# A change to a kernel

A Trainium2 kernel in raw Bass. Each change is traced through the code before it is run; then its result is given, and at the end why.

## The inputs

From the reference program:

~~~python
kernel_name = 'mk_seq_postln_d1_jaxref_r8_e421c1'
~~~

The reference program's inputs, by name, type and shape:

~~~text
L0_attn_x: float32 [4, 256, 512]
L0_attn_wq: float32 [512, 512]
L0_attn_wk: float32 [512, 512]
L0_attn_wv: float32 [512, 512]
L0_attn_wo: float32 [512, 512]
L0_ffn_w_gate: float32 [1376, 512]
L0_ffn_w_up: float32 [1376, 512]
L0_ffn_w_down: float32 [512, 1376]
~~~

## The kernel

This version passes the check below. Parts that the changes do not touch are left out, as marked.

~~~python
import concourse.bass as bass
from concourse import mybir
from contextlib import ExitStack
F32 = mybir.dt.float32
F32R = mybir.dt.float32r
# ... lines 6 to 12 stand in the diff
NI = -(-INTER // P)
NT = T // P
NTT = B * NT
NC = C // P
SW = 3 * P
BIG = 1.0e30
HUGE = 3.0e38
SLOT = 8 * D
SROWS = 6 * D
QPAIR = 2
OCT = 8
PAIRS = H // QPAIR
OCTS = H // OCT
NP = B * PAIRS
NO = B * OCTS
NQ = NP // 2
MROWS = SROWS + 2 * OCT
# ... lines 30 to 37 left out
HALF = 512
NHALF = B * T // HALF
K_ID = 0
K_MASK = K_ID + P
K_ROT = K_MASK + 2 * P
# ... lines 43 to 77 stand in the diff
    with ctx:
        def sb(name, shape, dt, where=ctx):
            return where.enter_context(nc.sbuf_tensor(name, shape, dt))
        K = sb("K", [P, NK], F32)
        ident = K[:, K_ID:K_ID + P]
        Y03 = sb("Y03", [P, 4 * C], F32)
        XH, XR, XL = [None] * 2, [None] * 2, [None] * 2
        with ExitStack() as phy:
            XH[1] = sb("XH1", [P, NC, T], F32R, phy)
            with ExitStack() as phx:
                XR[1] = sb("XR1", [P, NC, T], F32, phx)
# ... lines 89 to 95 left out
        WQH = sb("WQH", [P, 3, NC, C], F32R, ph1)
        WQL = sb("WQL", [P, 3, NC, C], F32R, ph1)
        XH[0] = sb("XH0", [P, NC, T], F32R, ph1)
        with ExitStack() as phx:
            XR[0] = sb("XR0", [P, NC, T], F32, phx)
        XL[0] = sb("XL0", [P, NC, T], F32R, ph1)
# ... lines 102 to 104 left out
        QT = [sb(f"QT{o}", [P, 2, OCT, T], BF16, ph1) for o in range(OCTS)]
        with ExitStack() as ph0:
            w_raw = sb("w_raw", [P, 4, NC, C], F32, ph0)
        PTS = sb("PTS", [P, R_PTS, SW], F32, ph1)
        OT = sb("OT", [P, H // 4, T], F32, ph1)
# ... lines 110 to 112 left out
        V = sb("V", [P, 2, NT, H, 32], F32, ph1)
        WOH = sb("WOH", [P, NC, C], F32R, ph1)
        WOL = sb("WOL", [P, NC, C], F32R, ph1)
        RES = sb("RES", [P, NT, C], F32, ph1)
        MT = sb("MT", [P, 2, T], BF16, ph1)
        MP = sb("MP", [P, 2, NT, 2, OCT], BF16, ph1)
        nb = sb("nb", [P, 2, NT, OCT], F32, ph1)
        identb = sb("identb", [P, NT, P], BF16, ph1)
        maskb = sb("maskb", [P, NT, P], BF16, ph1)
        SM = sb("SM", [P, 2, SW], F32, ph1)
# ... lines 123 to 126 left out
        with ExitStack() as ph3:
            d_sb = sb("d_sb", [P, 2, C], F32, ph3)
            d_c = sb("d_c", [P, 2, C], F32, ph3)
            d_a = sb("d_a", [P, 2, C], F32, ph3)
            d_s = sb("d_s", [P, 2, C], F32, ph3)
            d_n = sb("d_n", [P, 2, 2, C], F32, ph3)
            z = sb("z", [P, 2, C], F32, ph3)
            o = sb("o", [P, 2, C], F32, ph3)
        NS = 4
        GH = sb("GH", [P, NS, 2 * NC * P], F32R)
        GL = sb("GL", [P, NS, 2 * NC * P], F32R)
# ... lines 138 to 144 stand in the diff
        f_s = sb("f_s", [P, HALF], F32)
        f_n = sb("f_n", [P, 2, HALF], F32)
        wd_raw = sb("wd_raw", [P, 2, C], F32)
        YH.append(sb("YH1", [P, NC, HALF], F32R))
        YL.append(sb("YL1", [P, NC, HALF], F32R))
        IQ = sb("IQ", [P, NI * B * T], F32R)
        DH = sb("DH", [P, NI, C], F32R)
        DL = sb("DL", [P, NI, C], F32R)
        bank = [ctx.enter_context(nc.psum_tensor(f"bank{i}", [P, 512], F32)) for i in range(4)]
        s_pair = ctx.enter_context(nc.psum_tensor("s_pair", [P, 2, 512], F32))
        st_pair = ctx.enter_context(nc.psum_tensor("st_pair", [P, 2, 512], F32))
# ... lines 156 to 164 stand in the diff
        S = {n: ctx.enter_context(nc.semaphore("s_" + n)) for n in names}
        block = ctx.enter_context(nc.Block())
        def wait(eng, name, value):
            if not (isinstance(value, int) and value <= 0):
                eng.wait_ge(S[name], value)
# ... lines 170 to 172 left out
        def rotated(m, half):
            heads = slice(half * (H // 2), (half + 1) * (H // 2))
            return RQ[:, m, :].rearrange("p (h o d) -> p h o d", o=1, d=D)[:, heads, :, :]
# ... lines 176 to 200 stand in the diff
                wait(sp, "wd_lo", i - 1)
                sp.dma_start(wd_raw[:, slot, :], wd[bass.ds(i, 1)].rearrange("o p n -> p (o n)")).then_inc(S[f"wd_in{slot}"], 16)
            for c in range(NC):
                sp.dma_start(XR[0][:, c, :], xT[0, c * P:(c + 1) * P]).then_inc(S[f"x_in{c}"], 16)
            for u in range(NC, len(UNITS)):
                w, c, n = UNITS[u]
                sp.dma_start(w_raw[:, w, c:c + n, :], wqkvo[w, c * P:(c + n) * P].rearrange("(c p) n -> p c n", p=P)).then_inc(S[f"w_in{u}"], 16)
                if u == NC + 1:
# ... lines 209 to 241 stand in the diff
            load_wd(2, 0)
            load_wd(3, 1)
            with sp.Fori(NS + 2, NI - 1, 2) as i:
# ... lines 245 to 250 left out
            for t in range(NTT):
                sp.wait_ge(S["z_out"], t + 1)
                sp.dma_start(out[t * P:(t + 1) * P, :], o[:, t % 2, :]).then_inc(S[f"stored{t % 2}"], 16)
            for r in range(2):
                sp.wait_ge(S[f"stored{r}"], 16 * NTT // 2)
        @block.gpsimd
        def _(pool):
            for i in range(2):
                nc.gpsimd.memset(V[:, i, :, :, :], 0.0).then_inc(S["v_init"], 1)
                pool.wait_ge(S["v_init"], 2 * i + 1)
                nc.gpsimd.memset(V[:, i, :, :, D:D + 1], 1.0).then_inc(S["v_init"], 1)
            def split_gu(i, raw, slot):
                pool.wait_ge(S["gu_hi"], i + 1)
                nc.gpsimd.tensor_tensor(GL[:, slot, :], gu_raw[:, raw, :], GH[:, slot, :].bitcast(F32), ALU.subtract).then_inc(S["gu_lo"], 1)
            def split_wd(i, slot):
                pool.wait_ge(S["wd_hi"], i + 1)
                at = bass.ds(i, 1)
                nc.gpsimd.tensor_tensor(DL[:, at, :].rearrange("p o n -> p (o n)"), wd_raw[:, slot, :],
                                        DH[:, at, :].rearrange("p o n -> p (o n)").bitcast(F32), ALU.subtract).then_inc(S["wd_lo"], 1)
            def x_lo(n):
                pool.wait_ge(S["xh"], n)
                nc.gpsimd.tensor_tensor(XL[n % 2][:, :, :], XR[n % 2][:, :, :], XH[n % 2][:, :, :].bitcast(F32), ALU.subtract).then_inc(S["xl"], 1)
            def rest(n, half, m):
                pool.wait_ge(S["hi"], n * 8 + half * 4 + m + 1)
                nc.gpsimd.tensor_tensor(rotated(m, half), rotated(m, half), slots(n, m, half, slice(PIECE1, PIECE1 + 1)), ALU.subtract).then_inc(S["rest"], 1)
# ... lines 276 to 293 stand in the diff
                    for m in {9: [0, 1], 10: [2], 11: [3]}.get(s, []):
# ... lines 295 to 304 stand in the diff
            split_wd(0, 0)
            split_wd(1, 1)
            split_gu(4, 0, 0)
# ... lines 308 to 321 left out
        def _(act):
            def w_hi(u):
                w, c, n = UNITS[u]
                act.wait_ge(S[f"w_in{u}"], 16)
                nc.scalar.activation(WQH[:, w, c:c + n, :] if w < 3 else WOH[:, c:c + n, :], w_raw[:, w, c:c + n, :], ACT.Copy).then_inc(S["w_hi"], 1)
            def x_hi_first(c):
                act.wait_ge(S[f"x_in{c}"], 16)
# ... lines 329 to 344 stand in the diff
            def first_piece(n, half, m):
                act.wait_ge(S["rope"], n * 4 + m + 1)
                for i in range(2):
                    wait(act, f"stk{i}" if half else f"stk{2 + i}", 64 * (n + half))
                at = (Q_AT, K_AT)[m // NT][0]
                nc.scalar.activation(slots(n, m, half, at), rotated(m, half).broadcast_to((P, H // 2, 3, D)), ACT.Copy).then_inc(S["hi"], 1)
            def second_piece(n, half, m):
                act.wait_ge(S["rest"], n * 8 + half * 4 + m + 1)
                at = (Q_AT, K_AT)[m // NT][1]
                nc.scalar.activation(slots(n, m, half, at), rotated(m, half).broadcast_to((P, H // 2, 2, D)), ACT.Copy).then_inc(S["mid"], 1)
# ... lines 355 to 361 stand in the diff
                u = 2 * p % R_PTS
                nc.scalar.activation(PTS[:, u:u + 2, :], st_pair[:, :, 0:SW], ACT.Exp, scale=-1.0).then_inc(S["pr"], 1)
            def pv_out(q):
                act.wait_ge(S["pv"], q + 1)
                n, g = divmod(q, H // 4)
                wait(act, "ob", n * 4 - (NT if g < H // 8 else 0))
                nc.scalar.activation(OT[:, g, :], bAV[:, 0:T], ACT.Copy).then_inc(S["ot"], 1)
            def chan_hi(n, k):
                act.wait_ge(S["oT"], n * 2 + k + 1)
                wait(act, "yp", n * NT)
                nc.scalar.activation(OH[:, 2 * k:2 * k + 2, :], bTR[:, :].rearrange("p (c t) -> p c t", c=2), ACT.Copy).then_inc(S["oh"], 1)
            def y_hi(t, at):
                half, r = divmod(t, NTT // NHALF)
                act.wait_ge(S["yt"], t + 1)
                nc.scalar.activation(YH[half][:, :, r * P:(r + 1) * P], bank[at][:, :].rearrange("p (c t) -> p c t", c=NC), ACT.Copy).then_inc(S["yh"], 1)
            def evacuate(item):
                kind, n, b, at = item[:4]
# ... lines 379 to 384 left out
                elif kind == "gate":
                    act.wait_ge(S["g_mm"], n + 1)
                    act.wait_ge(S["lo"], 8 * B)
                    nc.scalar.activation(f_sil[:, n, :], bank[at][:, :], ACT.Copy).then_inc(S["gu_out"], 1)
                elif kind == "up":
                    act.wait_ge(S["u_mm"], n + 1)
                    for i in range(OCTS):
                        act.wait_ge(S[f"stk{i}"], 64 * B)
                    nc.scalar.activation(f_v[:, n, :], bank[at][:, :], ACT.Copy).then_inc(S["gu_out"], 1)
            def split_gu(i, raw, slot, used):
                act.wait_ge(S[f"gu_in{raw}"], (i - raw) * 8 + 16)
                wait(act, "u_mm", used)
                nc.scalar.activation(GH[:, slot, :], gu_raw[:, raw, :], ACT.Copy).then_inc(S["gu_hi"], 1)
            def split_wd(i, slot):
                act.wait_ge(S[f"wd_in{slot}"], (i - slot) * 8 + 16)
                nc.scalar.activation(DH[:, bass.ds(i, 1), :].rearrange("p o n -> p (o n)"), wd_raw[:, slot, :], ACT.Copy).then_inc(S["wd_hi"], 1)
            for c in range(NC):
                act.dma_start(w_raw[:, 0, c, :], wqkvo[0, c * P:(c + 1) * P]).then_inc(S[f"w_in{c}"], 16)
            for c in range(NC):
                x_hi_first(c)
                w_hi(c)
            w_hi(4)
            w_hi(5)
            act.wait_ge(S["k_in"], 16)
            for name, dst, at in (("ident", identb, K_ID), ("mask", maskb, K_MASK + P)):
                twice = K[:, at:at + P].rearrange("p (o k) -> p o k", o=1).broadcast_to((P, NT, P))
# ... lines 411 to 429 stand in the diff
                    max_out((g - LAG_M) // 4)
                if LAG_ST <= g < NP + LAG_ST:
# ... lines 432 to 438 stand in the diff
                            second_piece(b, 1, m - 1)
                    if s == 3:
                        second_piece(b, 1, 3)
                if b + 1 < B:
                    for m in {9: [0, 1], 10: [2], 11: [3]}.get(s, []):
                        first_piece(b + 1, 0, m)
                        if m:
                            second_piece(b + 1, 0, m - 1)
                    if s == 11:
                        second_piece(b + 1, 0, 3)
                if b + 2 < B and s == 12:
                    x_hi(b + 2)
                for item in turned(g):
                    if item[0] == "chan":
# ... lines 453 to 465 stand in the diff
                nc.scalar.activation(f_sil[:, slot, :], src, ACT.Silu, scale=1.0 / 128).then_inc(S["sil"], 1)
            def magnitude_and_sign(n):
                act.wait_ge(S["f_clip"], n + 1)
                nc.scalar.activation(f_a[:, :], f_c[:, :], ACT.Abs).then_inc(S["f_abs"], 1)
                nc.scalar.activation(f_s[:, :], f_c[:, :], ACT.Sign).then_inc(S["f_sgn"], 1)
# ... lines 471 to 478 stand in the diff
            magnitude_and_sign(1)
            act.wait_ge(S["y_out"], NTT)
            magnitude_and_sign(2)
# ... lines 482 to 484 left out
            for n in range(NS, 2 * NS):
                silu(n, n % 2)
# ... lines 487 to 504 left out
            for t in range(NTT):
# ... lines 506 to 509 left out
                nc.scalar.activation(d_sb[:, r, :], bD[r][:, :], ACT.Copy, scale=128.0).then_inc(S["d_out"], 1)
# ... lines 511 to 514 left out
        def _(dve):
            def w_lo(u):
                w, c, n = UNITS[u]
                dve.wait_ge(S["w_hi"], u + 1)
                c = slice(c, c + n)
                hi, lo = (WQH[:, w, c, :], WQL[:, w, c, :]) if w < 3 else (WOH[:, c, :], WOL[:, c, :])
                nc.vector.tensor_tensor(lo, w_raw[:, w, c, :], hi.bitcast(F32), ALU.subtract).then_inc(S["w_lo"], 1)
            def rotate(n, m, at):
                a, t = divmod(m, NT)
                dve.wait_ge(S["t1"], n * 4 + m + 1)
                wait(dve, "lo", (n - 1) * 8 + 4 + m + 1)
                cos = K[:, K_ROT + 4 * t + 2 * a:K_ROT + 4 * t + 2 * a + 1]
                src = bank[at][:, :].rearrange("p (h e d) -> p h e d", e=2, d=D // 2)
# ... lines 528 to 533 left out
            def third_piece(n, half, m):
                dve.wait_ge(S["mid"], n * 8 + half * 4 + m + 1)
                at = (Q_AT, K_AT)[m // NT][2]
                nc.vector.tensor_tensor(slots(n, m, half, at), rotated(m, half), slots(n, m, half, slice(PIECE2, PIECE2 + 1)), ALU.subtract).then_inc(S["lo"], 1)
            def maximum(p):
# ... lines 539 to 542 left out
                for half in range(2):
                    for t, cols in ((0, slice(0, P)), (1, slice(P, SW))):
                        above = K[:, K_MASK + P:K_MASK + 2 * P] if t == 0 else K[:, K_MASK:K_MASK + 2 * P]
                        last = nc.vector.tensor_tensor_reduce(out=SM[:, half, cols], in0=s_pair[:, half, cols], in1=above, scale=1.0, scalar=HUGE,
# ... lines 547 to 552 left out
                nc.vector.tensor_scalar(MP[:, r, :, 0, :], nb[:, r, :, :], -1.0, None, ALU.mult).then_inc(S["mp0"], 1)
# ... lines 554 to 556 left out
            def normalise(n, u):
                half, t = divmod(u, NT)
                dve.wait_ge(S["ob"], n * 4 + u + 1)
                src = bTR[:, :].rearrange("p (h d) -> p h d", d=32)
# ... lines 561 to 566 left out
            def chan_lo(n, k):
                dve.wait_ge(S["oh"], n * 2 + k + 1)
                nc.vector.tensor_tensor(OL[:, 2 * k:2 * k + 2, :], bTR[:, :].rearrange("p (c t) -> p c t", c=2),
                                        OH[:, 2 * k:2 * k + 2, :].bitcast(F32), ALU.subtract).then_inc(S["ol"], 1)
            def residual(n, t, at):
                dve.wait_ge(S["xn_in"], n * 16 + 16)
                dve.wait_ge(S["yp"], n * NT + t + 1)
# ... lines 574 to 580 left out
            def layernorm(n, t):
                dve.wait_ge(S["ln_rstd"], n * NT + t + 1)
                nc.vector.tensor_scalar(y_tile(n * NT + t), RES[:, t, :], mv[:, t, 0:1], mv[:, t, 3:4],
                                        ALU.subtract, ALU.mult).then_inc(S["y_out"], 1)
            def y_lo(t, at):
                half, r = divmod(t, NTT // NHALF)
                dve.wait_ge(S["yh"], t + 1)
                nc.vector.tensor_tensor(YL[half][:, :, r * P:(r + 1) * P], bank[at][:, :].rearrange("p (c t) -> p c t", c=NC),
                                        YH[half][:, :, r * P:(r + 1) * P].bitcast(F32), ALU.subtract).then_inc(S["yl"], 1)
            def use(item):
                kind, n, b, at = item[:4]
# ... lines 592 to 602 left out
            nc.vector.memset(strips[:, :, :, SROWS:P], 0.0).then_inc(S["pads"], 1)
            dve.wait_ge(S["pads"], 1)
            own = QS[:, 1, :, :].rearrange("p t (o h k) -> p t o h k", h=OCT, k=P)
            for h in range(OCT):
                last = nc.vector.memset(own[:, :, :, h, SROWS + h:SROWS + h + OCT + 1:OCT], 1.0)
            last.then_inc(S["pads"], 1)
            for c in range(NC):
                dve.wait_ge(S["xh0"], c + 1)
                nc.vector.tensor_tensor(XL[0][:, c, :], XR[0][:, c, :], XH[0][:, c, :].bitcast(F32), ALU.subtract).then_inc(S["xl0"], 1)
                w_lo(c)
            w_lo(4)
            w_lo(5)
# ... lines 615 to 648 stand in the diff
            def whole(src, halves, wholes, sem, count):
                nc.vector.tensor_scalar(halves, src, -QUARTER, TO_HALVES, ALU.add, ALU.add).then_inc(S[sem], 1)
                dve.wait_ge(S[sem], count + 1)
                nc.vector.tensor_scalar(wholes, halves, TO_WHOLES, FROM_WHOLES, ALU.add, ALU.add).then_inc(S[sem], 1)
                dve.wait_ge(S[sem], count + 2)
            def truncate(n, at, v):
# ... lines 655 to 659 left out
                nc.vector.tensor_tensor(IQ[:, bass.ds(at, HALF)], f_n[:, 1, :], f_s[:, :], ALU.mult).then_inc(S["iq"], 1)
            normalise(B - 1, 2)
            silu_up(0, 0, 0)
# ... lines 663 to 672 stand in the diff
                use(item)
            truncate(1, B * T, 1)
            silu_up(3, 1, 3)
            truncate(2, 2 * B * T, 2)
            truncate(3, 3 * B * T, 3)
            for n in range(NS, 2 * NS):
                silu_up(n, n % 2, n % 4)
                truncate(n, (n - NS) * B * T + HALF, n % 4)
# ... lines 681 to 691 left out
            def second_layernorm(t):
# ... lines 693 to 696 left out
                nc.vector.tensor_scalar(o[:, r, :], z[:, r, :], mz[:, r, 0:1], mz[:, r, 3:4], ALU.subtract, ALU.mult).then_inc(S["z_out"], 1)
# ... lines 698 to 716 left out
        def _(pe):
            def product(dst, c, ah, al, bh, bl):
                nc.tensor.matmul(dst, ah, bh, start=(c == 0), stop=False)
                nc.tensor.matmul(dst, ah, bl, start=False, stop=False)
                return nc.tensor.matmul(dst, al, bh, start=False, stop=(c == NC - 1))
            def wait_read(item):
# ... lines 723 to 729 stand in the diff
                if before:
                    wait_read(before[-1])
            def turn_free(item):
                if TURN.index(item):
                    wait_read(TURN[TURN.index(item) - 1])
            def weights_by_y(dst, slot, k, c, half):
                wh, wl = (m[:, slot, :].rearrange("p (k c n) -> p k c n", k=2, c=NC) for m in (GH, GL))
                return product(dst[:, :], c, wh[:, k, c, :], wl[:, k, c, :], YH[half][:, c, :], YL[half][:, c, :])
            def dense(item, c):
                what, n, m, at = item[:4]
                dst = bank[at]
                if c == 0:
                    bank_free(item)
                if what == "proj":
# ... lines 744 to 762 stand in the diff
                    done = "yp"
                elif what in ("gate", "up"):
                    if c == 0:
                        pe.wait_ge(S["gu_lo"], n + 1)
                        pe.wait_ge(S["yl"], NTT // 2)
                    last = weights_by_y(dst, n, what == "up", c, 0)
                    done = "g_mm" if what == "gate" else "u_mm"
                else:
                    pe.wait_ge(S["y_out"], n + 1)
                    for i in range(NC):
                        last = nc.tensor.transpose(dst[:, i * P:(i + 1) * P], y_tile(n)[:, i * P:(i + 1) * P], ident)
                    done = "yt"
                if c == chunks(item) - 1:
                    last.then_inc(S[done], 1)
# ... lines 777 to 789 stand in the diff
                    for g in range(groups):
                        last = nc.tensor.transpose(bTR[:, g * P:(g + 1) * P], OT[:, half * groups + g, t * P:(t + 1) * P], ident)
                    last.then_inc(S["ob"], 1)
                else:
                    pe.wait_ge(S["on"], m * 4 + 2 * (n + 1))
                    for i in range(2):
                        for t in range(NT):
# ... lines 797 to 802 stand in the diff
                if j % 4 == 0:
                    pe.wait_ge(S[f"stk{o}"], 64 * (b + 1))
                wait(pe, "mx", p)
                for half in range(2):
                    q = QT[o][0:SROWS, 0, (2 * j + half) % OCT, :]
                    k = QT[o][0:SROWS, 1, (2 * j + half) % OCT, :]
                    to = s_pair[:, half, :]
                    nc.tensor.matmul(to[:, 0:P], q[:, 0:P], k[:, 0:P], start=True, stop=True)
                    last = nc.tensor.matmul(to[:, P:SW], q[:, P:T], k[:, 0:T], start=True, stop=True)
                last.then_inc(S["sc"], 1)
            def shifted(p):
                b, j = divmod(p, PAIRS)
                g = p // 4
                if p % 4 == 0:
                    pe.wait_ge(S[f"mq{g % 2}"], 16 * (g // 2 + 1))
                wait(pe, "pr", p)
                for half in range(2):
                    q = QT[g % OCTS][0:MROWS, 0, (2 * j + half) % OCT, :]
                    k = QT[g % OCTS][0:MROWS, 1, (2 * j + half) % OCT, :]
                    to = st_pair[:, half, :]
                    nc.tensor.matmul(to[:, 0:T], maskb[:, 0, :], identb[:, :, :], start=True, stop=False)
                    nc.tensor.matmul(to[:, P:T], k[:, P:T], q[:, P:T], start=False, stop=False)
                    nc.tensor.matmul(to[:, 0:P], k[:, 0:P], q[:, 0:P], start=False, stop=True)
                    last = nc.tensor.matmul(to[:, T:SW], k[:, 0:P], q[:, P:T], start=True, stop=True)
                last.then_inc(S["stt"], 1)
# ... lines 828 to 833 stand in the diff
                for key, to, blocks in ((0, slice(0, T), slice(0, 3, 2)), (1, slice(P, T), slice(1, 2))):
                    for r in range(4):
                        h = 4 * g + r
                        probs = PTS[:, h % R_PTS, :].rearrange("p (k q) -> p k q", q=P)[:, blocks, :]
                        last = nc.tensor.matmul(bAV[32 * r:32 * r + 32, to], V[:, b % 2, key, h, :], probs,
                                                start=(key == 0), stop=(key == 1))
                last.then_inc(S["pv"], 1)
            def gate(n, i, slot, half, bank):
                pe.wait_ge(S["gu_lo"], i + 1)
                if not (isinstance(n, int) and n < 4):
                    pe.wait_ge(S["sil"], n - 1)
                for c in range(NC):
                    last = weights_by_y(bG[bank], slot, 0, c, half)
                last.then_inc(S["g_mm"], 1)
            def up(n, slot, half, bank):
                if not (isinstance(n, int) and n < 4):
                    pe.wait_ge(S["uv"], n - 1)
                for c in range(NC):
                    last = weights_by_y(bU[bank], slot, 1, c, half)
                last.then_inc(S["u_mm"], 1)
            pe.wait_ge(S["v_init"], 2)
            for n in (16, 8):
                nc.tensor.matmul(st_pair[:, 0, 0:32 * n], V[:, 0, 0, 0:4, :], V[:, 0, 0, 0:n, :], start=True, stop=True)
            for w in range(2):
# ... lines 858 to 864 stand in the diff
            pe.wait_ge(S["mask"], 1)
            for at in (2, 3):
                wait_read(DENSE[at])
            for g in range(STEPS):
# ... lines 869 to 875 stand in the diff
                    pv((g - LAG_PV) // 2)
                for item in DENSE:
                    k, n = g - item[4], item[5]
                    if item[4] >= 0 and 0 <= k < n:
                        for c in range(chunks(item) * k // n, chunks(item) * (k + 1) // n):
# ... lines 881 to 896 stand in the diff
                    dense(item, c)
            pe.wait_ge(S["yl"], NTT)
            for n in range(NS, 2 * NS):
                gate(n, n - NS, n - NS, 1, n % 2)
                up(n, n - NS, 1, n % 2)
            with pe.Fori(NS, NI - 1, 2) as i:
                for u in range(2):
                    for half in range(NHALF):
                        gate(NHALF * (i + u) + half, i + u, u, half, half)
                        up(NHALF * (i + u) + half, u, half, half)
# ... lines 907 to 909 left out
            for t in range(NTT):
                wait(pe, "d_out", t - 1)
                for i in range(NI):
# ... lines 913 to 922 left out
                    last = nc.tensor.matmul(bD[t % 2][:, :], a, DL[:, i, :], start=False, stop=(i == NI - 1))
                last.then_inc(S["dn"], 1)
def kernel(**inputs):
# ... lines 926 to 948 left out
    for name, v in (("xT", xs.transpose(0, 2, 1)), ("x", xs), ("wqkvo", wqkvo), ("wgu", gu), ("wd", wd), ("consts", k)):
        v = np.ascontiguousarray(v)
        arrays[name] = v
        args.append(nc.dram_tensor(name, v.shape, mybir.dt.from_np(v.dtype), kind="ExternalInput").ap())
    args.append(nc.dram_tensor("out", (B * T, C), F32, kind="ExternalOutput").ap())
# ... lines 954 to 956 left out
~~~

## The check

Each version is built for the chip and then run in the instruction-level simulator with its race detector on. The run must end, and the outputs must be finite and agree with the reference within bounds. A version can fail by a data race, a semaphore race, a deadlock, NaN or inf, wrong values, a read of memory that it has not written, or a refusal by the build. The simulator fills memory that was never written with NaN and refuses most reads of bytes that still belong to an earlier tile.

## Change 1, to the kernel above

~~~diff
--- before.py
+++ after.py
@@ -6,7 +6,6 @@
 BF16 = mybir.dt.bfloat16
 ALU = mybir.AluOpType
 ACT = mybir.ActivationFunctionType
-AX = mybir.AxisListType
 P = 128
 B, T, C, H, D = 4, 256, 512, 32, 16
 INTER = 1376
@@ -43,35 +42,34 @@
 K_HALF = K_ROT + 4 * NT
 NK = K_HALF + 1
 LAG_ST, LAG_PV, LAG_M = 7, 10, 5
+STEPS = NP + LAG_PV - 1
 R_PTS = 8
-DENSE = [("proj", m, 0, (0, 1, 4, 5, 0, 1)[m], -1, 0) for m in range(6)]
+DENSE = [("proj", m, 0, (0, 1, 4, 5, 0, 1)[m], -1, 0) for m in range(6)] + [("proj", 4 + t, 1, t, -1, 0) for t in range(NT)]
 TURN = []
 for b in range(B):
     g = b * PAIRS
+    if b:
+        DENSE += [("outp", 1, b - 2, 1, g, 2)] if b > 1 else []
     if b + 1 < B:
-        DENSE += [("proj", m, b + 1, m % 2, g + 1 + 2 * m, 2) for m in range(6)]
+        DENSE += [("proj", m, b + 1, m % 2, g + 1 + 2 * m, 2) for m in range(6 if b else 4)]
     else:
-        DENSE += [("yt", t, 0, t % 2, g + 1 + t, 1) for t in range(4)]
-        DENSE += [("gate", 0, 0, 0, g + 5, 2), ("up", 0, 0, 1, g + 7, 2), ("gate", 1, 0, 0, g + 9, 2), ("up", 1, 0, 1, g + 11, 2)]
+        DENSE += [("yt", 0, 0, 0, g, 1), ("yt", 1, 0, 1, g + 2, 1), ("yt", 2, 0, 0, g + 3, 1), ("yt", 3, 0, 1, g + 4, 1)]
+        DENSE += [(kind, n, 0, int(kind == "up"), g + 5 + 3 * n + (kind == "up"), 2) for n in range(3) for kind in ("gate", "up")]
     if b:
-        DENSE += [("outp", 0, b - 1, 0, g + 13, 2), ("outp", 1, b - 1, 1, g + 15, 1)]
-    for s in range(PAIRS):
-        if (g + s) >= LAG_M and (g + s - LAG_M) % 4 == 0:
-            TURN.append(("max", 0, (g + s - LAG_M) // 4, g + s))
-        for kind, n, at in (("back", 0, 1), ("back", 1, 2), ("chan", 0, 3), ("back", 2, 9), ("back", 3, 10), ("chan", 1, 11)):
-            if b and s == at:
-                TURN.append((kind, n, b - 1, g + s))
-DENSE += [("yt", 4, 0, 0, NP + 3, 1), ("yt", 5, 0, 1, NP + 4, 1), ("outp", 0, B - 1, 0, NP + 9, 0), ("outp", 1, B - 1, 1, NP + 9, 0),
-          ("yt", 6, 0, 0, NP + 9, 0), ("yt", 7, 0, 1, NP + 9, 0)]
-TURN += [("max", 0, NO - 1, NP + 1), ("back", 0, B - 1, NP + 1), ("back", 1, B - 1, NP + 2), ("chan", 0, B - 1, NP + 3),
-         ("back", 2, B - 1, NP + 9), ("back", 3, B - 1, NP + 9), ("chan", 1, B - 1, NP + 9)]
-STEPS = NP + LAG_PV - 1
+        DENSE += [("outp", 0, b - 1, 0, g + 14, 2)]
+        TURN += [(kind, n, b - 1, g + at) for kind, n, at in (("back", 0, 1), ("back", 1, 3), ("chan", 0, 5), ("back", 2, 9), ("back", 3, 11), ("chan", 1, 13))]
+DENSE += [("outp", 1, B - 2, 1, NP, 2), ("yt", 4, 0, 0, NP + 4, 1), ("yt", 5, 0, 1, NP + 5, 1),
+          ("outp", 0, B - 1, 0, STEPS, 0), ("outp", 1, B - 1, 1, STEPS, 0), ("yt", 6, 0, 0, STEPS, 0), ("yt", 7, 0, 1, STEPS, 0)]
+TURN += [("back", 0, B - 1, NP + 1), ("back", 1, B - 1, NP + 3), ("chan", 0, B - 1, NP + 5),
+         ("back", 2, B - 1, STEPS), ("back", 3, B - 1, STEPS), ("chan", 1, B - 1, STEPS)]
+GU_STEPS = (3 * PAIRS - 1, 3 * PAIRS + 1, 3 * PAIRS + 5, 3 * PAIRS + 7)
+EARLY = 3
 def chunks(item):
     return NC if item[0] in ("proj", "outp", "gate", "up") else 1
 def ended(g):
     return [i for i in DENSE if i[5] and i[4] + i[5] - 1 == g]
 def turned(g):
-    return [i for i in TURN if i[3] == g and i[0] != "max"]
+    return [i for i in TURN if i[3] == g]
 UNITS = [(0, c, 1) for c in range(NC)] + [(w, c, 2) for w in (1, 2, 3) for c in range(0, NC, 2)]
 def layer(nc, xT, x, wqkvo, wgu, wd, consts, out):
     ctx = ExitStack()
@@ -138,7 +136,7 @@
         gu_raw = sb("gu_raw", [P, 2, 2 * NC * P], F32)
         YH = [sb("YH0", [P, NC, HALF], F32R)]
         YL = [sb("YL0", [P, NC, HALF], F32R)]
-        f_sil = sb("f_sil", [P, 2, HALF], F32)
+        f_sil = sb("f_sil", [P, EARLY, HALF], F32)
         f_v = sb("f_v", [P, 4, HALF], F32)
         f_c = sb("f_c", [P, HALF], F32)
         f_a = sb("f_a", [P, HALF], F32)
@@ -156,9 +154,9 @@
         bank += [s_pair[:, 0, :], s_pair[:, 1, :], st_pair[:, 0, :], st_pair[:, 1, :]]
         bAV, bTR = bank[2], bank[3]
         bD, bG, bU = bank[2:4], bank[4:6], bank[6:8]
-        names = """w_in0 w_in1 w_in2 w_in3 w_in4 w_in5 w_in6 w_in7 w_in8 w_in9 k_in x_in0 x_in1 x_in2 x_in3 xh0 xl0 xt_in0 xt_in1 xn_in gu_in0 gu_in1 wd_in0 wd_in1
-                   ident mask pads v_init w_hi w_lo v_lo xh xl
-                   proj t1 rope hi rest mid lo v_sb stk0 stk1 stk2 stk3 sc mx mp0 mp mt_t mt_c mq0 mq1 stt pr pv ot ob rd on oT oh ol yp
+        names = """w_in0 w_in1 w_in2 w_in3 w_in4 w_in5 w_in6 w_in7 w_in8 w_in9 k_in x_in0 x_in1 x_in2 x_in3 xh0 xl0 xl1 xt_in0 xt_in1 xn_in gu_in0 gu_in1 wd_in0 wd_in1
+                   ident mask pads v_init w_hi w_lo xh xl
+                   proj vals t1 rope hi rest mid lo v_sb stk0 stk1 stk2 stk3 sc mx mp0 mp mt_t mt_c mq0 mq1 stt pr pv ot ob rd on oT oh ol yp
                    res ln_dve ln_var ln_rstd y_out yt yh yl
                    gu_hi gu_lo wd_hi wd_lo g_mm u_mm gu_out sil uv f_clip f_abs f_sgn f_whole iq
                    dn d_out o_clip o_abs o_sgn o_whole o_dve z_var z_rstd z_out stored0 stored1""".split()
@@ -176,25 +174,22 @@
         @block.sync
         def _(sp):
             def load_xt(b):
-                wait(sp, "proj", (b - 1) * 6)
+                wait(sp, "proj", (b - 1) * 4)
+                wait(sp, "vals", (b - 1) * NT)
                 sp.dma_start(XR[b % 2][:, :, :], xT[b].rearrange("(c p) t -> p c t", p=P)).then_inc(S[f"xt_in{b % 2}"], 16)
             def load_xn(b):
                 wait(sp, "y_out", b * NT)
                 sp.dma_start(RES[:, :, :], x[b].rearrange("(t p) c -> p t c", p=P)).then_inc(S["xn_in"], 16)
             def stacks(k):
                 b, o = divmod(k, OCTS)
-                sp.wait_ge(S["lo"], b * 8 + (o // 2) * 4 + 4)
                 wait(sp, "stt", 4 * (k - OCTS) + 4)
                 for a in range(2):
                     for t in range(NT):
+                        sp.wait_ge(S["lo"], b * 8 + (o // 2) * 4 + a * NT + t + 1)
                         sp.dma_start_transpose(QT[o][:, a, :, t * P:(t + 1) * P],
                                                QS[:, a, t, (o % 2) * OCT * P:(o % 2 + 1) * OCT * P]).then_inc(S[f"stk{o}"], 16)
-            def maxima(g):
-                sp.wait_ge(S["mt_c"], g + 1)
-                sp.dma_start(QT[g % OCTS][SROWS:MROWS, 0, :, :],
-                             MT[0:2 * OCT, g % 2, :].rearrange("p (o t) -> p o t", o=1).broadcast_to((2 * OCT, OCT, T))).then_inc(S[f"mq{g % 2}"], 16)
             def load_gu(i, slot):
-                wait(sp, "proj", 6 * B)
+                sp.wait_ge(S["vals"], NT * B)
                 wait(sp, "gu_lo", i - 1)
                 sp.dma_start(gu_raw[:, slot, :], wgu[bass.ds(i, 1)].rearrange("o p n -> p (o n)")).then_inc(S[f"gu_in{slot}"], 16)
             def load_wd(i, slot):
@@ -209,33 +204,25 @@
                     sp.dma_start(K[:, :], consts).then_inc(S["k_in"], 16)
             load_xt(1)
             load_xn(0)
-            for k in range(OCTS):
+            for k in range(NO):
                 stacks(k)
                 if k == 1:
                     load_xt(2)
-            maxima(0)
-            for k in range(OCTS, NO):
-                maxima(k - 3)
-                stacks(k)
-                if k == 5:
+                if k == 6:
                     load_xt(3)
-                if k == 10:
+                if k == 11:
                     load_xn(1)
-                if k == 13:
+                if k == 12:
                     load_gu(0, 0)
                     load_gu(1, 1)
                 if k == 14:
-                    load_xn(2)
                     load_gu(2, 0)
-                if k == 15:
                     load_gu(3, 1)
-            maxima(NO - 3)
+            load_xn(2)
             for i in range(OCTS):
                 sp.wait_ge(S[f"stk{i}"], 64 * B)
             load_wd(0, 0)
             load_wd(1, 1)
-            maxima(NO - 2)
-            maxima(NO - 1)
             load_xn(B - 1)
             load_gu(4, 0)
             load_gu(5, 1)
@@ -276,18 +263,11 @@
             def rstd(n, t):
                 pool.wait_ge(S["ln_var"], n * NT + t + 1)
                 nc.gpsimd.tensor_tensor(mv[:, t, 3:4], mv[:, t, 2:3], K[:, K_HALF:K_HALF + 1], ALU.pow).then_inc(S["ln_rstd"], 1)
-            for u in (6, 7):
-                pool.wait_ge(S["w_hi"], u + 1)
-                c = slice(UNITS[u][1], UNITS[u][1] + 2)
-                nc.gpsimd.tensor_tensor(WQL[:, 2, c, :], w_raw[:, 2, c, :], WQH[:, 2, c, :].bitcast(F32), ALU.subtract).then_inc(S["v_lo"], 1)
             for m in range(4):
                 rest(0, 0, m)
-            x_lo(1)
-            for m in range(4):
-                rest(0, 1, m)
             for g in range(STEPS):
                 b, s = divmod(g, PAIRS)
-                if 0 < b < B:
+                if b < B:
                     for m in {1: [0], 2: [1, 2], 3: [3]}.get(s, []):
                         rest(b, 1, m)
                 if b + 1 < B:
@@ -295,10 +275,10 @@
                         rest(b + 1, 0, m)
                 if b + 2 < B and s == 13:
                     x_lo(b + 2)
-                if 1 < b <= B and s in (0, 1):
-                    rstd(b - 2, s)
-                if b == B - 1 and s in (1, 3, 5, 9):
-                    i = (1, 3, 5, 9).index(s)
+                if b > 1 and s in (0, 2):
+                    rstd(b - 2, s // 2)
+                if g in GU_STEPS:
+                    i = GU_STEPS.index(g)
                     split_gu(i, i % 2, i)
             rstd(B - 1, 0)
             rstd(B - 1, 1)
@@ -329,16 +309,17 @@
                 nc.scalar.activation(XH[0][:, c, :], XR[0][:, c, :], ACT.Copy).then_inc(S["xh0"], 1)
             def x_hi(n):
                 act.wait_ge(S[f"xt_in{n % 2}"], (n + 1) // 2 * 16)
-                wait(act, "proj", (n - 1) * 6)
+                wait(act, "proj", (n - 1) * 4)
+                wait(act, "vals", (n - 1) * NT)
                 nc.scalar.activation(XH[n % 2][:, :, :], XR[n % 2][:, :, :], ACT.Copy).then_inc(S["xh"], 1)
             def sine(n, m, at):
                 a, t = divmod(m, NT)
-                act.wait_ge(S["proj"], n * 6 + m + 1)
+                act.wait_ge(S["proj"], n * 4 + m + 1)
                 wait(act, "rope", n * 4 + m)
                 sin = K[:, K_ROT + 4 * t + 2 * a + 1:K_ROT + 4 * t + 2 * a + 2]
                 nc.scalar.activation(T1[:, :], bank[at][:, :], ACT.Copy, scale=sin).then_inc(S["t1"], 1)
             def values(n, t, at):
-                act.wait_ge(S["proj"], n * 6 + 4 + t + 1)
+                act.wait_ge(S["vals"], n * NT + t + 1)
                 wait(act, "pv", (n - 1) * (H // 4))
                 act.wait_ge(S["v_init"], 4)
                 nc.scalar.activation(V[:, n % 2, t, :, 0:D], bank[at][:, :].rearrange("p (h d) -> p h d", d=D), ACT.Copy).then_inc(S["v_sb"], 1)
@@ -355,7 +336,10 @@
             def max_out(g):
                 act.wait_ge(S["mt_t"], g + 1)
                 wait(act, f"mq{g % 2}", 16 * (g // 2))
-                nc.scalar.activation(MT[0:2 * OCT, g % 2, :], bTR[0:2 * OCT, 0:P].bitcast(BF16), ACT.Copy).then_inc(S["mt_c"], 1)
+                nc.scalar.activation(MT[0:2 * OCT, g % 2, :], bAV[0:2 * OCT, T:T + P].bitcast(BF16), ACT.Copy).then_inc(S["mt_c"], 1)
+                act.wait_ge(S["mt_c"], g + 1)
+                act.dma_start(QT[g % OCTS][SROWS:MROWS, 0, :, :],
+                              MT[0:2 * OCT, g % 2, :].rearrange("p (o t) -> p o t", o=1).broadcast_to((2 * OCT, OCT, T))).then_inc(S[f"mq{g % 2}"], 16)
             def exps(p):
                 act.wait_ge(S["stt"], p + 1)
                 wait(act, "pv", (2 * p - R_PTS) // 4 + 1)
@@ -411,19 +395,21 @@
                 nc.scalar.activation(dst[:, :, :], twice, ACT.Copy).then_inc(S[name], 1)
             for m in range(4):
                 sine(0, m, DENSE[m][3])
-                w_hi(6 + m)
+                if m == 0:
+                    w_hi(6)
+                    w_hi(7)
                 first_piece(0, 0, m)
+                if m == 1:
+                    x_hi(1)
                 if m:
                     second_piece(0, 0, m - 1)
             second_piece(0, 0, 3)
             for t in range(NT):
                 values(0, t, t)
-            x_hi(1)
-            for m in range(4):
-                first_piece(0, 1, m)
-                if m:
-                    second_piece(0, 1, m - 1)
-            second_piece(0, 1, 3)
+            w_hi(8)
+            w_hi(9)
+            for t in range(NT):
+                values(1, t, t)
             for g in range(STEPS):
                 b, s = divmod(g, PAIRS)
                 if LAG_M <= g <= NP + 1 and (g - LAG_M) % 4 == 0:
@@ -432,7 +418,7 @@
                     exps(g - LAG_ST)
                 if g >= LAG_PV and g % 2 == 0:
                     pv_out((g - LAG_PV) // 2)
-                if 0 < b < B:
+                if b < B:
                     for m in {1: [0], 2: [1, 2], 3: [3]}.get(s, []):
                         first_piece(b, 1, m)
                         if m:
@@ -453,13 +439,13 @@
                         chan_hi(item[2], item[1])
                 for item in ended(g):
                     evacuate(item)
-                if b == B - 1 and s in (0, 2, 4, 8):
-                    i = (0, 2, 4, 8).index(s)
+                if g in GU_STEPS:
+                    i = GU_STEPS.index(g)
                     split_gu(i, i % 2, i, 0)
             def silu(n, slot):
-                src = f_sil[:, slot, :] if isinstance(n, int) and n < 2 else bG[slot][:, :]
+                src = f_sil[:, slot, :] if isinstance(n, int) and n < EARLY else bG[slot][:, :]
                 act.wait_ge(S["g_mm"], n + 1)
-                if isinstance(n, int) and n < 2:
+                if isinstance(n, int) and n < EARLY:
                     act.wait_ge(S["gu_out"], 2 * n + 1)
                 elif isinstance(n, int) and n < 4:
                     act.wait_ge(S["uv"], n - 1)
@@ -471,8 +457,8 @@
             silu(0, 0)
             silu(1, 1)
             chan_hi(B - 1, 1)
+            silu(2, 2)
             magnitude_and_sign(0)
-            silu(2, 0)
             silu(3, 1)
             for item in DENSE[-2:]:
                 evacuate(item)
@@ -615,34 +601,37 @@
             dve.wait_ge(S["k_in"], 16)
             for m in range(4):
                 rotate(0, m, DENSE[m][3])
+                if m == 0:
+                    w_lo(6)
+                    w_lo(7)
+                if m == 1:
+                    dve.wait_ge(S["xh"], 1)
+                    nc.vector.tensor_tensor(XL[1][:, :, :], XR[1][:, :, :], XH[1][:, :, :].bitcast(F32), ALU.subtract).then_inc(S["xl1"], 1)
                 if m:
                     third_piece(0, 0, m - 1)
             third_piece(0, 0, 3)
             w_lo(8)
             w_lo(9)
-            dve.wait_ge(S["v_lo"], 2)
-            for m in range(4):
-                third_piece(0, 1, m)
             for g in range(STEPS):
                 b, s = divmod(g, PAIRS)
                 if g < NP:
                     maximum(g)
                     if g % 4 == 3:
                         max_pieces(g // 4)
-                if 0 < b < B:
+                if b < B:
                     for m in {3: [0, 1], 4: [2, 3]}.get(s, []):
                         third_piece(b, 1, m)
                 if b + 1 < B:
                     for m in {11: [0, 1], 12: [2, 3]}.get(s, []):
                         third_piece(b + 1, 0, m)
-                if 1 < b <= B and s in (1, 2):
-                    layernorm(b - 2, s - 1)
+                if b > 1 and s in (1, 3):
+                    layernorm(b - 2, s // 2)
                 for item in turned(g - 1):
                     use(item)
                 for item in ended(g - 1):
                     use(item)
             def silu_up(n, slot, v):
-                early = isinstance(n, int) and n < 2
+                early = isinstance(n, int) and n < EARLY
                 dve.wait_ge(S["sil"], n + 1)
                 dve.wait_ge(S["gu_out" if early else "u_mm"], 2 * n + 2 if early else n + 1)
                 nc.vector.tensor_tensor(f_v[:, v, :], f_sil[:, slot, :], f_v[:, v, :] if early else bU[slot][:, :], ALU.mult).then_inc(S["uv"], 1)
@@ -663,10 +652,10 @@
             normalise(B - 1, 3)
             silu_up(1, 1, 1)
             chan_lo(B - 1, 1)
+            silu_up(2, 2, 2)
             truncate(0, 0, 0)
             residual(B - 1, 0, 0)
             residual(B - 1, 1, 1)
-            silu_up(2, 0, 2)
             for t in range(NT):
                 layernorm(B - 1, t)
             for item in DENSE[-2:]:
@@ -723,7 +712,7 @@
                 name, n, b = item[:3]
                 sem, count = {"proj": ("rope", 4 * b + n + 1) if n < 4 else ("v_sb", NT * b + n - 3), "outp": ("res", NT * b + n + 1),
                               "yt": ("yl", n + 1), "gate": ("gu_out", 2 * n + 1), "up": ("gu_out", 2 * n + 2),
-                              "max": ("mt_c", b + 1), "back": ("on", 4 * b + n + 1), "chan": ("ol", 2 * b + n + 1)}[name]
+                              "back": ("on", 4 * b + n + 1), "chan": ("ol", 2 * b + n + 1)}[name]
                 pe.wait_ge(S[sem], count)
             def bank_free(item):
                 before = [i for i in DENSE[:DENSE.index(item)] if i[3] == item[3]]
@@ -744,19 +733,17 @@
                     w, t = divmod(n, NT)
                     if m == 0:
                         pe.wait_ge(S["xl0"], c + 1)
+                    elif c == 0 and m == 1:
+                        pe.wait_ge(S["xl1"], 1)
                     elif c == 0:
-                        pe.wait_ge(S["xh"], m)
-                        pe.wait_ge(S["xl"], m)
-                    if w == 2:
-                        pe.wait_ge(S["v_lo"], c // 2 + 1)
-                    else:
-                        pe.wait_ge(S["w_lo"], c + 1 if w == 0 else NC + c // 2 + 1)
+                        pe.wait_ge(S["xl"], m - 1)
+                    pe.wait_ge(S["w_lo"], c + 1 if w == 0 else NC + 2 * (w - 1) + c // 2 + 1)
                     tok = slice(t * P, (t + 1) * P)
                     last = product(dst[:, :], c, XH[m % 2][:, c, tok], XL[m % 2][:, c, tok], WQH[:, w, c, :], WQL[:, w, c, :])
-                    done = "proj"
+                    done = "proj" if w < 2 else "vals"
                 elif what == "outp":
                     if c == 0:
-                        pe.wait_ge(S["w_lo"], NC + 4)
+                        pe.wait_ge(S["w_lo"], NC + 6)
                         pe.wait_ge(S["ol"], m * 2 + 2)
                     tok = slice(n * P, (n + 1) * P)
                     last = product(dst[:, :], c, OH[:, c, tok], OL[:, c, tok], WOH[:, c, :], WOL[:, c, :])
@@ -777,13 +764,7 @@
             def turn(item):
                 what, n, m, _ = item
                 turn_free(item)
-                if what == "max":
-                    pe.wait_ge(S["mp"], m + 1)
-                    for t in range(NT):
-                        last = nc.tensor.transpose(bTR[0:2 * OCT, t * P // 2:(t + 1) * P // 2].bitcast(BF16),
-                                                   MP[:, m % 2, t, :, :].rearrange("p k h -> p (k h)"), identb[:, 0, :])
-                    last.then_inc(S["mt_t"], 1)
-                elif what == "back":
+                if what == "back":
                     half, t = divmod(n, NT)
                     groups = H // 8
                     pe.wait_ge(S["ot"], m * 2 * groups + (half + 1) * groups)
@@ -797,6 +778,13 @@
                             last = nc.tensor.transpose(bTR[:, i * T + t * P:i * T + (t + 1) * P],
                                                        ON[:, t, (2 * n + i) * P:(2 * n + i + 1) * P], ident)
                     last.then_inc(S["oT"], 1)
+            def maxima(g):
+                pe.wait_ge(S["mp"], g + 1)
+                wait(pe, "ot", (4 * g + LAG_M - 1 - LAG_PV) // 2 + 1)
+                for t in range(NT):
+                    last = nc.tensor.transpose(bAV[0:2 * OCT, T + t * P // 2:T + (t + 1) * P // 2].bitcast(BF16),
+                                               MP[:, g % 2, t, :, :].rearrange("p k h -> p (k h)"), identb[:, 0, :])
+                last.then_inc(S["mt_t"], 1)
             def scores(p):
                 b, j = divmod(p, PAIRS)
                 o = j // 4
@@ -828,6 +816,7 @@
             def pv(q):
                 b, g = divmod(q, H // 4)
                 wait(pe, "ot", q)
+                wait(pe, "mt_c", min((2 * q + LAG_PV - LAG_M) // 4 + 1, NO))
                 pe.wait_ge(S["pr"], 2 * q + 2)
                 if g == 0:
                     pe.wait_ge(S["v_sb"], b * NT + NT)
@@ -858,7 +847,7 @@
                 for c in range(NC):
                     for item in DENSE[w * NT:(w + 1) * NT]:
                         dense(item, c)
-            for item in DENSE[2 * NT:3 * NT]:
+            for item in DENSE[2 * NT:4 * NT]:
                 for c in range(NC):
                     dense(item, c)
             pe.wait_ge(S["ident"], 1)
@@ -869,7 +858,7 @@
                 if g < NP:
                     scores(g)
                 if LAG_M <= g <= NP + 1 and (g - LAG_M) % 4 == 0:
-                    turn([i for i in TURN if i[0] == "max" and i[3] == g][0])
+                    maxima((g - LAG_M) // 4)
                 if LAG_ST <= g < NP + LAG_ST:
                     shifted(g - LAG_ST)
                 if g >= LAG_PV and g % 2 == 0:
@@ -881,16 +870,16 @@
                             dense(item, c)
                 for item in turned(g):
                     turn(item)
-                if g == NP + 3:
+                if g == NP + 2:
                     pe.wait_ge(S["mx"], NP)
-                    gate(2, 2, 2, 0, 0)
-                if g == NP + 6:
                     gate(3, 3, 3, 0, 1)
             pe.wait_ge(S["pr"], NP)
-            up(2, 2, 0, 0)
             turn(TURN[-3])
-            up(3, 3, 0, 1)
-            turn(TURN[-2])
+            for c in range(NC):
+                if c == 2:
+                    turn(TURN[-2])
+                last = weights_by_y(bU[1], 3, 1, c, 0)
+            last.then_inc(S["u_mm"], 1)
             turn(TURN[-1])
             for item in DENSE[-4:]:
                 for c in range(chunks(item)):
~~~

### Trace

1. Hunks in order.
   - Constants: `STEPS` moves up. DENSE gains projections 4 and 5 of batch 1 before the loop, three early gate/up pairs and a later `outp`. TURN loses "max". New `GU_STEPS` and `EARLY = 3`.
   - SBUF: `f_sil` goes from 2 to `EARLY` slots.
   - Semaphores: `v_lo` out, `xl1` and `vals` in.
   - SP: `load_xt` and `load_gu` waits, `stacks` waits on `lo` per transpose, `maxima` leaves, loads are reordered.
   - Pool: loses the value-weight lows, `x_lo(1)` and the early second half.
   - ACT: `x_hi`, `sine` and `values` counts, `max_out` into its own DMA, early values, `silu`.
   - DVE: w_lo(6), w_lo(7), XL[1], layernorm steps, `silu_up`.
   - PE: semaphore names, `maxima` into bAV columns T:T+P, `pv` waits on `mt_c`, the tail.

2. Values on `vals`. `proj` now gets 4 per batch and `vals` 2. `load_xt(2)` waits proj 4 and vals 2, the last readers of XH[0]/XL[0] for batch 0. `load_xt(3)` waits proj 8 and vals 4. Batch 1's values run before the loop, and batch 2's run at steps 25..28. Could `xl` miscount without x_lo(1)? x_lo(2) makes it 1 and PE waits `m - 1` = 1 for m=2; m=3 waits 2. `xl1` has one increment and one waiter. This closes.

3. Start-up order. ACT issues w_hi(6), w_hi(7) after sine(0,0) and x_hi(1) after first_piece(0,0,1). DVE takes w_lo(6), w_lo(7) after rotate(0,0). PE's values need `w_lo` >= 4+2+c//2+1 = 7, 8. w_hi(8) sits behind values(1,1), which needs `xl1`, which needs `xh` 1, already issued. DVE's w_lo(8) follows its last third_piece(0,0). There is no cycle. `outp` waits w_lo 10, and ten are issued.

4. Second half of batch 0 inside the loop. first_piece(0,1,0) at ACT step 1 waits stk0 and stk1 >= 64, which needs `lo` 4, reached before DVE's loop. third_piece(0,1,·) runs at DVE steps 3 and 4. rotate(1,0) is used at step 3 behind third_piece(0,1,0), so its wait on lo 5 is met. stacks(2) is ready for scores(8). Each transpose waits `a * NT + t + 1`, and third_piece counts in that m order. This closes.

5. Maxima in bAV. At step 4g+5 PE waits ot = (4g-6)//2+1 = 2g-2, exactly the pv calls issued so far (last one 2g-3 at step 4g+4). `pv(q)` waits (2q+5)//4+1 maxima copies: q=0 gives 2 (steps 5 and 9); q=31 gives min(17, 16) = 16. So, with `shifted(0)`'s wait on `mq0` at step 7 ahead of `maxima(1)`, TensorE never writes the bank while ScalarE reads it. The Trainium skill's PSUM page says a bf16 transpose clears the bank's bits; does that break a sum? Each `pv` call opens and closes its groups itself, and `maxima` falls between calls. Columns 256..383 are disjoint from 0:T. This closes.

6. The DMA on ACT waits its own `mt_c`. It writes QT rows 96..111. The earlier readers, shifted up to 4(g-4)+3, are behind ACT's exps up to 4g-3. The rows come after the octet's stacks because scores waited on `stk`. The next stacks waits `stt`, behind shifted's wait on `mq`. This closes.

7. Banks 0 and 1 late. The last batch has outp1 at 48..49 and yt at 48, 50, 51, 52. Gates start at 53, 56, 59 and ups at 54, 57, 60. Then come outp0 at 62, outp1 at 64, and yt4, yt5 at 68, 69. DENSE keeps that order per bank, so `before[-1]` is the right reader. y_out reaches 3 and 4 at DVE 49 and 51, before yt2 and yt3. gu splits at 47, 49, 53, 55 follow load_gu(0..3); load_gu(2) follows stacks(14), which needs lo 32 (DVE 52) and stt 44 (step 50). There is no deadlock here.

8. `f_sil` grows by 2 KiB per partition. Every tensor allocated after it moves by that amount if the late allocations reuse the ph1 region in order. Late sizes in KiB: GH 16, GL 16, gu_raw 8, YH0 8, YL0 8, a total of 56. ph1's start: WQH 24, WQL 24, XH0 4, XL0 4, also 56. So `f_sil` starts where lines 102 to 104 begin. Those lines are left out. The unprinted T1 (2), RQ (8) and QS (2·2·2048·2 bytes = 16), sized by their uses, make 26, after which QT0 starts at 82.
   - Before: f_sil 56..60, f_v ..68, f_c, f_a, f_s ..74, f_n ..78, wd_raw 78..82, ending exactly where QS ends.
   - After: f_sil 56..62, f_v ..70, f_c, f_a, f_s ..76, f_n ..80, wd_raw 80..84. Slot 1 covers 82..84, the first 2 KiB of QT0.
   The printed waits agree with this map: the gate copy waits `lo` (RQ), while the up copy and `load_wd` wait all `stk` (QS read).

9. Is QT0 finished when `load_wd(1, 1)` writes slot 1? The first 2 KiB of QT0 are four q heads, read by shifted(48) and shifted(49) at PE steps 55 and 56. The load stands behind `sp.wait_ge(S[f"stk{i}"], 64 * B)`. Its latest condition is stacks(15), which waits stt 4·11+4 = 48, meaning shifted(47) only. `load_xn(2)` adds y_out 4 (DVE step 51), and load_gu(3) adds gu_lo 2. `wait(sp, "wd_lo", i - 1)` is void for i=1. Nothing requires stt 49 or 50. The DMA write and TensorE's reads of QT0 have no order between them.

10. Remaining shifts. YH1 moves to 84..92 and YL1 to 92..100, written from step 68 on. YH1 and YL1 span QT0, QT1 and 2 KiB of QT2. QT2's last octet is 14, shifted by step 66, and step 68's transposes follow it in PE order. IQ is written after the loop. Space: K 1572, Y03 8192, a further 8192 and 192512 for the late part give 210468 bytes; the ≈208 KiB usable is about 212992. The small unseen tensors probably fit.

11. Tail. gate(3) at step 66 waits mx 64 before using s_pair's second bank. up(3) goes to st_pair's second bank after pr 64. silu(2,2) reads f_sil slot 2; silu(3,1) reuses slot 1 after uv 2. This closes.

12. The forecast rests on steps 8 and 9. The bAV sharing and the counts hold. The moved `wd_raw` slot 1 overlaps QT0 and its load lacks a wait on shifted(49). The remaining doubt is the placement in the left-out lines 102 to 104, though the sizes match to the KiB. A data race on SBUF is the likely first failure.

Verdict before the run: it fails with a data race (chance of passing: 30 in 100).

### Result

The version failed with a data race.

~~~text
RaceCondition: Single-core race (core 0)
WRITE(wd_raw) without proper synchronization with prior op READ(QT0) which is PE instruction #1254, but this WRITE is only synchronized with PE instructions through #1226. The current op is SDMA packets on HWDGE queue of SP (qSPDynamicHW) engines 0,1,2,3,4,5,6,7,8,9,10,11,12,13,14,15 (#86 on engine 0).
Prior Instruction I-4306 :  PE Matmult out=[dt.float32@st_pair_set+256:[[1024, 128], [1, 128]]] in=[dt.bfloat16@QT0_set+128:[[4096, 112], [1, 128]], dt.bfloat16@QT0_set+2048:[[4096, 112], [1, 128]]] start_tensor_calc=True stop_tensor_calc=True tile_size=(128, 128) tile_position=(0, 0) 
Current Instruction I-230 :  SP DMACopy out=[dt.float32@wd_raw_set+512:[[1024, 128], [1, 512]]] in=[dt.float32@wd_set+65536:[[512, 128], [1, 512]]] queue=qSPDynamicHW mode=Copy oob_is_err=True cce_op=AluOpType.bypass single_packet=False ant_dge_precooked=True  update:S[s_wd_in1]+=16
~~~

## Trying a fix

Step 9 found this: the WRITE(wd_raw) at float offset 512 is `load_wd(1, 1)`, and PE #1254, reading `QT0` at offsets 128 and 2048, is the last matmul of shifted(48), beyond the covered #1226. The load needs `stt` 50, which also covers shifted(49).

~~~diff
--- before.py
+++ after.py
@@ -223,4 +223,5 @@
                 sp.wait_ge(S[f"stk{i}"], 64 * B)
             load_wd(0, 0)
+            sp.wait_ge(S["stt"], 50)
             load_wd(1, 1)
             load_xn(B - 1)
~~~

`stt` reaches 50 at the last matmul of shifted(49), so the slot 1 write follows every read of the first four q heads of `QT0`. PE reaches that at step 56, and nothing it needs by then stands behind this load on SP, so no deadlock is expected. The other tensors allocated after `f_sil` also moved by 2 KiB; a hidden overlap of `DH`, whose first splits are likely in left-out lines, or of `DL` is the main remaining risk. Chance of passing: 84 in 100.

The patched version passed the check.

The run confirms that the wait on `stt` closes the race and that no deadlock or second fault follows in the simulator; the patched version was not run on a chip. The first try's cause errs once: the read is not "the last matmul of shifted(48)" but the last of its half 0. Moving `load_wd(1, 1)` behind `load_xn(B - 1)`, which waits `y_out` 6, would also order it.

## Why change 1 failed

The rule, from the message and the code: a write to reused SBUF must be ordered after the last reads and writes of the old bytes; between this SP load and TensorE's reads only a semaphore chain gives that order. Before the change, by the sizes, `wd_raw` ended where `QS` ends, and the `stk` waits covered the last reads of `QS`. The Trainium skill's overview calls unsynced access to the same memory a real hazard, so a chip is exposed too.

The trace in hindsight. The forecast was right. Steps 8 and 9 decided it, with the right pair, slot and missing `stt` count. Step 3 is false: "w_hi(8) sits behind values(1,1), which needs `xl1`". `w_hi(8)` and `w_hi(9)` stand after the `values(0, t, t)` loop and before `values(1, t, t)`; the absence of a cycle still holds. Step 8 guessed the order and sizes of `T1`, `RQ` and `QS` in left-out lines; the message settles the `wd_raw`/`QT0` overlap, though not each guessed size. Step 10's space total also leaned on unseen tensors; the build got through to the race detector, so space sufficed. The trace named no second fault, and the patched version showed none.

To carry over. When a tensor in a region that reuses released SBUF grows, recompute which old tensor each later allocation now covers, and check that its writes are ordered after the last reads and writes of the bytes they cover; a wait chosen for the former neighbour does not carry over.
